# A change to a kernel

A Trainium2 kernel in raw Bass. Each change is traced through the code before it is run; then its result is given, and at the end why.

## The inputs

From the reference program:

~~~python
kernel_name = 'mk_adj_resnorm_d1_adj_r2_a086b0'
_drawn_inputs = setup_inputs
def setup_inputs(seed: int=0):
    np.random.seed(seed)
    _w = jnp.asarray
    def _rec_inputs():
        import jax
        import jax.numpy as jnp
        _gk = jax.random.key(seed)
        x = -0.0005963 + 1.001 * jax.random.normal(jax.random.fold_in(_gk, 1), (2048, 256), jnp.float32)
        _a = jax.random.bernoulli(jax.random.fold_in(_gk, 2), 0.00195312, (2048, 2048))
        _a = jnp.logical_or(_a, jnp.swapaxes(_a, -1, -2))
        _a = jnp.logical_or(_a, jnp.eye(2048, dtype=bool))
        _af = _a.astype(jnp.float32)
        adj = _af
        return (x, adj)
    x, adj = _rec_inputs()
    def _L0_gnn_setup():
        import jax, jax.numpy as jnp
        import numpy as np
        N = 3072
        D_IN = 256
        D_OUT = 256
        DENSITY = 0.005
        key = jax.random.key(seed)
        ks = jax.random.split(key, 12)
        x = jax.random.normal(ks[0], (N, D_IN), dtype=jnp.float32)
        adj_a = (jax.random.uniform(ks[1], (N, N)) < DENSITY).astype(jnp.float32)
        adj_b = (jax.random.uniform(ks[2], (N, N)) < DENSITY).astype(jnp.float32)
        W_sa = jax.random.normal(ks[3], (D_IN, D_OUT), dtype=jnp.float32) * (1.414 / np.sqrt(D_IN + D_OUT))
        a_sa = jax.random.normal(ks[4], (1, 2 * D_OUT), dtype=jnp.float32) * (1.414 / np.sqrt(1 + 2 * D_OUT))
        stdv = 1.0 / np.sqrt(D_OUT)
        W_gcnb = jax.random.uniform(ks[5], (D_IN, D_OUT), minval=-stdv, maxval=stdv, dtype=jnp.float32)
        b_gcnb = jax.random.uniform(ks[6], (D_OUT,), minval=-stdv, maxval=stdv, dtype=jnp.float32)
        s = 1.0 / np.sqrt(2 * D_IN)
        Wa = jax.random.uniform(ks[7], (1, 2 * D_IN), minval=-s, maxval=s, dtype=jnp.float32)
        ba = jax.random.uniform(ks[8], (1,), minval=-s, maxval=s, dtype=jnp.float32)
        Wb = jax.random.uniform(ks[9], (1, 2 * D_IN), minval=-s, maxval=s, dtype=jnp.float32)
        bb = jax.random.uniform(ks[10], (1,), minval=-s, maxval=s, dtype=jnp.float32)
        return {'x': x, 'adj_a': adj_a, 'adj_b': adj_b, 'W_sa': W_sa, 'a_sa': a_sa, 'W_gcnb': W_gcnb, 'b_gcnb': b_gcnb, 'Wa': Wa, 'ba': ba, 'Wb': Wb, 'bb': bb}
    _L0_gnn_all = _L0_gnn_setup()
    _L0_gnn_in = {k: v for k, v in _L0_gnn_all.items() if k in ('W_sa', 'a_sa', 'W_gcnb', 'b_gcnb', 'Wa', 'ba', 'Wb', 'bb')}
    del _L0_gnn_all
    return {'x': x, 'adj': adj, 'L0_gnn_W_sa': _L0_gnn_in['W_sa'], 'L0_gnn_a_sa': _L0_gnn_in['a_sa'], 'L0_gnn_W_gcnb': _L0_gnn_in['W_gcnb'], 'L0_gnn_b_gcnb': _L0_gnn_in['b_gcnb'], 'L0_gnn_Wa': _L0_gnn_in['Wa'], 'L0_gnn_ba': _L0_gnn_in['ba'], 'L0_gnn_Wb': _L0_gnn_in['Wb'], 'L0_gnn_bb': _L0_gnn_in['bb']}
def setup_inputs(seed=0):
    import zlib
    import numpy as np
    out = dict(_drawn_inputs(seed))
    spreads = {}
    factors = {'L0_gnn_a_sa': 2.97, 'L0_gnn_b_gcnb': 8.0, 'L0_gnn_Wa': 2.918}
    for name, (base, spread) in spreads.items():
        noise = np.random.default_rng([zlib.crc32(name.encode()), seed]).standard_normal(out[name].shape)
        drawn = base * np.exp(spread * noise) if base else spread * noise
        out[name] = jnp.asarray(drawn.astype(out[name].dtype))
    for name, factor in factors.items():
        out[name] = (out[name] * factor).astype(out[name].dtype)
    return out
~~~

## The kernel

This version passes the check below. Parts that the changes do not touch are left out, as marked.

~~~python
from contextlib import ExitStack
import concourse.bass as bass
from concourse import mybir
P = 128
ALU = mybir.AluOpType
ACT = mybir.ActivationFunctionType
F32 = mybir.dt.float32
F32R = mybir.dt.float32r
SLOPE = 0.01
EPS_ATTN = 1e-5
EPS_NORM = 1e-5
def gnn_layer(nc, x, adj, W_sa, a_sa, W_gcnb, b_gcnb, Wa, ba, Wb, bb, out):
    N, D = x.shape
    TILES = N // P
    KC = D // P
    QB = 4
    QPT = TILES // QB
    QUADS = TILES * QPT
    GT = 2
    QPG = GT * QPT
    GROUPS = TILES // GT
    BODY_TILES = 2 * GT
    BODY = BODY_TILES * QPT
    TURNS = TILES // BODY_TILES
    LOOK = 4
    PRO = 4
    PRO_TURNS = TILES // PRO
    XR = 2
    C_LR = D
    C_G = D + 2
    C_NBR = C_G + D
    C_OWN = C_NBR + 2
    WC = C_OWN + 2
    HN = D + 2
    GN = D + 2
    with ExitStack() as ctx:
        def sb(name, shape, dt=F32):
            return ctx.enter_context(nc.sbuf_tensor(name, shape, dt))
        def psum(name):
            return ctx.enter_context(nc.psum_tensor(name, [P, 512], F32))
        def sem(name):
            return ctx.enter_context(nc.semaphore(name))
        ident = sb("ident", [P, P])
        ident_r = sb("ident_r", [P, P], F32R)
        w_raw = sb("w_raw", [P, KC, WC])
        w_hi = sb("w_hi", [P, KC, WC], F32R)
        w_lo = sb("w_lo", [P, KC, WC], F32R)
# ... lines 48 to 52 left out
        x_in = sb("x_in", [P, XR, 2, D])
        xT_hi = sb("xT_hi", [P, PRO, D], F32R)
        xT_lo = sb("xT_lo", [P, PRO, D], F32R)
        score_99 = sb("score_99", [P, TILES, 2])
        own_logit = sb("own_logit", [P, TILES, 2])
        node_scale = sb("node_scale", [P, TILES, 1])
        row_eps = sb("row_eps", [P, TILES])
        sl_row = sb("sl_row", [P, N])
        h_hi = sb("h_hi", [P, TILES, HN], F32R)
        h_lo = sb("h_lo", [P, TILES, HN], F32R)
        y_hi = sb("y_hi", [P, TILES, GN], F32R)
        y_lo = sb("y_lo", [P, TILES, GN], F32R)
        adj_in = sb("adj_in", [P, 2, N], F32R)
        expo = sb("expo", [P, 2, TILES, GT * P])
        adjT = sb("adjT", [P, 4, QB * P], F32R)
        e_full = sb("e_full", [P, 2, QB * P])
# ... lines 69 to 77 left out
        tr = [psum(f"tr{i}") for i in range(4)]
        acc_e = [psum(f"acc_e{i}") for i in range(2)]
        acc_g = [psum(f"acc_g{i}") for i in range(2)]
# ... lines 81 to 84 left out
        biases_in = sem("biases_in")
        x_loaded = [sem(f"x_loaded{i}") for i in range(XR)]
        adj_loaded = [sem(f"adj_loaded{i}") for i in range(2)]
        xres_loaded = [sem(f"xres_loaded{i}") for i in range(2)]
        stored = [sem(f"stored{i}") for i in range(BODY_TILES)]
        ident_zero = sem("ident_zero")
        ident_ready = sem("ident_ready")
        ident_r_ready = sem("ident_r_ready")
        zeros_ready = sem("zeros_ready")
        gate_cols_tr = sem("gate_cols_tr")
        score_w = sem("score_w")
# ... lines 96 to 109 left out
        h_lo_ready = sem("h_lo_ready")
# ... lines 111 to 115 left out
        sl_row_ready = sem("sl_row_ready")
        cols_ready = sem("cols_ready")
        row_scale_exp = sem("row_scale_exp")
        expo_arg = sem("expo_arg")
        expo_ready = sem("expo_ready")
        adj_tr = sem("adj_tr")
        adjT_ready = sem("adjT_ready")
        e_ready = sem("e_ready")
        e_hi_ready = sem("e_hi_ready")
# ... lines 125 to 149 left out
        adj_rows = adj.rearrange("(t p) j -> t p j", p=P)
        out_rows = out.rearrange("(t p) d -> t p d", p=P)
        LOADED = 16
        BIASES = 3 * LOADED
        sl_banks = [tr[1], acc_e[1], acc_g[1], acc_e[1]]
        block = ctx.enter_context(nc.Block())
        def exists(it, n):
            return not isinstance(it, int) or BODY * it + n < QUADS
        def has_node_tile(it, s):
            return not isinstance(it, int) or PRO * it + s < TILES
        def run_node_tiles(eng, node_tile):
            for s in range(2):
                node_tile(0, s)
            with eng.Fori(0, PRO_TURNS - 1) as it:
                for s in range(2, 2 + PRO):
                    node_tile(it, s)
        def run_steps(eng, step, head_step):
            for n in range(QPG):
                head_step(n)
            with eng.Fori(0, TURNS - 1) as it:
                for n in range(QPG, QPG + BODY):
                    step(it, n)
            for n in range(QPG, BODY):
                step(TURNS - 1, n)
        @block.sync
        def _(sp):
            nc.sync.dma_start(x_in[:, 0], x_pairs[0]).then_inc(x_loaded[0], 16)
            nc.sync.dma_start(w_raw[:, :, 0:D], W_sa.rearrange("(k p) d -> p k d", p=P)).then_inc(w_sa_in, 16)
            nc.sync.dma_start(a_bcast[:], a_sa[0].partition_broadcast(P)).then_inc(a_in, 16)
            nc.sync.dma_start(w_raw[:, :, C_G:C_G + D],
                              W_gcnb.rearrange("(k p) d -> p k d", p=P)).then_inc(w_gcnb_in, 16)
            nc.sync.dma_start(gate_rows[0:2 * KC, :],
                              Wa.rearrange("o (c p) -> (o c) p", p=P)).then_inc(gate_rows_in, 16)
            nc.sync.dma_start(gate_rows[2 * KC:4 * KC, :],
                              Wb.rearrange("o (c p) -> (o c) p", p=P)).then_inc(gate_rows_in, 16)
            for s in range(1, XR):
                nc.sync.dma_start(x_in[:, s], x_pairs[s]).then_inc(x_loaded[s], 16)
            with sp.Fori(1, TILES // 2 // XR) as it:
                for s in range(XR):
                    sp.wait_ge(xT_tr, 2 * XR * it + 2 * s + 2 - 2 * XR)
                    nc.sync.dma_start(x_in[:, s], x_pairs[XR * it + s]).then_inc(x_loaded[s], 16)
            nc.sync.dma_start(bias_row[:], b_gcnb.partition_broadcast(P)).then_inc(biases_in, 16)
            nc.sync.dma_start(gate_bias[:, 0:1], ba.partition_broadcast(P)).then_inc(biases_in, 16)
            nc.sync.dma_start(gate_bias[:, 1:2], bb.partition_broadcast(P)).then_inc(biases_in, 16)
            for s in range(2):
                nc.sync.dma_start(x_res[:, s], x_rows[s]).then_inc(xres_loaded[s], 16)
            def store_row(t, s):
                sp.wait_ge(out_ready, t + 1)
                nc.sync.dma_start(out_rows[t], row[:, s]).then_inc(stored[s], 16)
            def load_x_res(t, s):
                nc.sync.dma_start(x_res[:, s % 2], x_rows[t]).then_inc(xres_loaded[s % 2], 16)
            with sp.Fori(0, TURNS - 1) as it:
                for s in range(BODY_TILES):
                    store_row(BODY_TILES * it + s, s)
                    load_x_res(BODY_TILES * it + s + 2, s)
            for s in range(BODY_TILES):
                store_row(TILES - BODY_TILES + s, s)
                if s < BODY_TILES - 2:
                    load_x_res(TILES - BODY_TILES + s + 2, s)
            for s in range(BODY_TILES):
                sp.wait_ge(stored[s], LOADED * TURNS)
        @block.gpsimd
        def _(pool):
            nc.gpsimd.memset(ident[:], 0.0).then_inc(ident_zero, 1)
            pool.wait_ge(ident_zero, 1)
            nc.gpsimd.affine_select(out=ident[:], in_=ident[:], compare_op=ALU.not_equal, fill=1.0, base=0,
                                    pattern=[[-1, P]], channel_multiplier=1).then_inc(ident_ready, 1)
            nc.gpsimd.memset(h_hi[:, :, D + 1:D + 2].bitcast(F32), 0.0).then_inc(zeros_ready, 1)
            nc.gpsimd.memset(h_lo[:, :, D + 1:D + 2].bitcast(F32), 0.0).then_inc(zeros_ready, 1)
            nc.gpsimd.memset(norm_consts[:, 0:1], EPS_NORM).then_inc(norm_consts_ready, 1)
            nc.gpsimd.memset(norm_consts[:, 1:2], -0.5).then_inc(norm_consts_ready, 1)
            pool.wait_ge(norm_consts_ready, 2)
            def load_adj(t, s):
                nc.gpsimd.dma_start(adj_in[:, s], adj_rows[t]).then_inc(adj_loaded[s], 16)
            def reload_adj(t, s):
                pool.wait_ge(adj_tr, QPT * t + QPT)
                load_adj(t + 2, s)
            def deviation(t, slot):
                pool.wait_ge(mom_ready, t + 1)
                nc.gpsimd.tensor_tensor(rstd[:, slot], moments[:, slot, 1:2], norm_consts[:, 0:1],
                                        ALU.add).then_inc(var_ready, 1)
                pool.wait_ge(var_ready, t + 1)
                nc.gpsimd.tensor_tensor(rstd[:, slot], rstd[:, slot], norm_consts[:, 1:2],
                                        ALU.pow).then_inc(rstd_ready, 1)
            def normalise(t, s):
                slot = s % 2
                deviation(t, slot)
                pool.wait_ge(rstd_ready, t + 1)
                pool.sem_inc(rstd_seen, 1)
                nc.gpsimd.tensor_scalar(row[:, s], row[:, s], moments[:, slot, 0:1], rstd[:, slot],
                                        ALU.subtract, ALU.mult).then_inc(out_ready, 1)
            pool.wait_ge(w_gcnb_hi, 1)
            nc.gpsimd.tensor_tensor(w_lo[:, :, C_G:C_G + D], w_raw[:, :, C_G:C_G + D],
                                    w_hi[:, :, C_G:C_G + D].bitcast(F32), ALU.subtract).then_inc(w_gcnb_lo, 1)
            pool.wait_ge(x_loaded[0], 2 * LOADED)
            load_adj(0, 0)
            pool.wait_ge(x_loaded[1], 2 * LOADED)
            load_adj(1, 1)
            for s in range(2):
                reload_adj(s, s)
            with pool.Fori(0, TURNS - 1) as it:
                for s in range(BODY_TILES):
                    reload_adj(BODY_TILES * it + s + 2, s % 2)
                    normalise(BODY_TILES * it + s, s)
            for s in range(BODY_TILES - 1):
                normalise(TILES - BODY_TILES + s, s)
            deviation(TILES - 1, (TILES - 1) % 2)
        @block.tensor
        def _(pe):
# ... lines 259 to 267 left out
            def project(it, s):
                pe.wait_ge(xT_hi_ready, PRO * it + s + 1)
                pe.wait_ge(xT_lo_ready, PRO * it + s + 1)
                first_use = isinstance(it, int) and PRO * it + s < 2
                for ps, lo_col, cols, bank_used, done in (
                        (acc_e[s % 2], 0, C_G, h_lo_ready, proj_e_done),
                        (acc_g[s % 2], C_G, WC - C_G, y_lo_ready, proj_g_done)):
                    if not first_use:
                        pe.wait_ge(bank_used, PRO * it + s - 1)
                    if first_use and s == 0 and ps is acc_e[0]:
                        for part in (w_sa_hi, w_sa_lo, score_w_lo):
                            pe.wait_ge(part, 1)
                    if first_use and s == 0 and ps is acc_g[0]:
                        for part in (w_gcnb_hi, w_gcnb_lo, gate_w_lo):
                            pe.wait_ge(part, 1)
                    terms = [(xt, w, k) for k in range(KC) for xt, w in ((xT_hi, w_hi), (xT_hi, w_lo), (xT_lo, w_hi))]
                    for n, (xt, w, k) in enumerate(terms):
                        last = nc.tensor.matmul(ps[:, 0:cols], xt[:, s % PRO, k * P:(k + 1) * P],
                                                w[:, k, lo_col:lo_col + cols],
                                                start=(n == 0), stop=(n == len(terms) - 1))
                    last.then_inc(done, 1)
# ... lines 289 to 291 left out
            pe.wait_ge(gate_rows_in, 2 * LOADED)
            nc.tensor.transpose(tr[3][:, 0:4 * KC], gate_rows[:], ident[0:4 * KC, 0:4 * KC]).then_inc(gate_cols_tr, 1)
            def node_tile(it, s):
                if has_node_tile(it, s + 2):
                    transpose_x(it, s + 2)
                project(it, s)
            run_node_tiles(pe, node_tile)
            def spread_sl(c):
                for b in range(QB):
                    last = nc.tensor.transpose(sl_banks[c][:, b * P:(b + 1) * P],
                                               score_99[:, c * QB + b, 0:1].broadcast_to([P, P]), ident[:])
                last.then_inc(sl_tr, 1)
            def transpose_adj(it, n):
                tile, q = n // QPT, n % QPT
                if q == 0:
                    pe.wait_ge(adj_loaded[tile % 2], (LOADED * (BODY_TILES // 2)) * it + LOADED * (tile // 2 + 1))
                if not (isinstance(it, int) and BODY * it + n < 4):
                    pe.wait_ge(adjT_ready, BODY * it + n - 3)
                for b in range(QB):
                    j = (q * QB + b) * P
                    last = nc.tensor.transpose(tr[n % 4][:, b * P:(b + 1) * P].bitcast(F32R),
                                               adj_in[:, tile % 2, j:j + P], ident_r[:])
                last.then_inc(adj_tr, 1)
            def multiply_adj(it, n):
                tile, q = n // QPT, n % QPT
                ps_g = acc_g[tile % 2]
                if q == 0 and not (isinstance(it, int) and BODY_TILES * it + tile < 2):
                    pe.wait_ge(g_scaled, BODY_TILES * it + tile - 1)
                pe.wait_ge(adjT_ready, BODY * it + n + 1)
                for b in range(QB):
                    j = q * QB + b
                    blk = adjT[:, n % 4, b * P:(b + 1) * P]
                    nc.tensor.matmul(ps_g[:, 0:GN], blk, y_hi[:, j], start=(j == 0), stop=False)
                    last = nc.tensor.matmul(ps_g[:, 0:GN], blk, y_lo[:, j], start=False, stop=(j == TILES - 1))
                last.then_inc(adj_mm_done, 1)
            def multiply_e(it, n):
                tile, q = n // QPT, n % QPT
                ps_e = acc_e[tile % 2]
                if q == 0 and not (isinstance(it, int) and BODY_TILES * it + tile < 2):
                    pe.wait_ge(z_ready, BODY_TILES * it + tile - 1)
                pe.wait_ge(e_hi_ready, BODY * it + n + 1)
                for b in range(QB):
                    j = q * QB + b
                    blk = e_hi[:, n % 4, b * P:(b + 1) * P]
                    nc.tensor.matmul(ps_e[:, 0:HN], blk, h_hi[:, j], start=(j == 0), stop=False)
                    nc.tensor.matmul(ps_e[:, 0:HN], blk, h_lo[:, j], start=False, stop=False)
                pe.wait_ge(e_lo_ready, BODY * it + n + 1)
                for b in range(QB):
                    j = q * QB + b
                    last = nc.tensor.matmul(ps_e[:, 0:HN], e_lo[:, n % 4, b * P:(b + 1) * P], h_hi[:, j],
                                            start=False, stop=(j == TILES - 1))
                last.then_inc(mm_done, 1)
            pe.wait_ge(h_lo_ready, QB)
            spread_sl(0)
            pe.wait_ge(ident_r_ready, 1)
            transpose_adj(0, 0)
            project(PRO_TURNS - 1, PRO - 2)
            pe.wait_ge(sl_row_ready, 1)
            transpose_adj(0, 1)
            project(PRO_TURNS - 1, PRO - 1)
            for n in range(2, LOOK):
                transpose_adj(0, n)
            pe.wait_ge(y_lo_ready, TILES - 1)
            for n in range(QPT - 1):
                multiply_adj(0, n)
            pe.wait_ge(h_lo_ready, TILES)
            spread_sl(1)
            pe.wait_ge(y_lo_ready, TILES)
            multiply_adj(0, QPT - 1)
            spread_sl(2)
            pe.wait_ge(zeros_ready, 2)
            pe.wait_ge(scale_col_lo, 1)
            def head_step(n):
                transpose_adj(0, n + LOOK)
                if n == 2:
                    pe.wait_ge(sl_row_ready, 2)
                    spread_sl(3)
                if n == QPT - 1:
                    pe.wait_ge(sl_row_ready, 3)
                if n == QPT:
                    pe.wait_ge(sl_row_ready, TILES // QB)
                if n >= QPT - 1:
                    multiply_adj(0, n + 1)
                multiply_e(0, n)
            def step(it, n):
                if exists(it, n + LOOK):
                    transpose_adj(it, n + LOOK)
                if exists(it, n + 1):
                    multiply_adj(it, n + 1)
                multiply_e(it, n)
            run_steps(pe, step, head_step)
        @block.scalar
        def _(act):
            act.wait_ge(ident_ready, 1)
            nc.scalar.copy(ident_r[:], ident[:]).then_inc(ident_r_ready, 1)
            def split_x(it, s):
                act.wait_ge(xT_tr, PRO * it + s + 1)
                if not (isinstance(it, int) and PRO * it + s < PRO):
                    act.wait_ge(proj_g_done, PRO * it + s - PRO + 1)
                nc.scalar.copy(xT_hi[:, s % PRO], tr[s % PRO][:, 0:D]).then_inc(xT_hi_ready, 1)
            def take_h(it, s):
                t = PRO * it + s
                act.wait_ge(proj_e_done, PRO * it + s + 1)
                nc.scalar.activation(node_scale[:, bass.ds(t, 1), :], acc_e[s % 2][:, C_LR + 1:C_LR + 2].unsqueeze(1),
                                     ACT.Exp, scale=-SLOPE).then_inc(node_scale_ready, 1)
                act.wait_ge(node_scale_ready, PRO * it + s + 1)
                nc.scalar.mul(h_hi[:, bass.ds(t, 1), 0:D], acc_e[s % 2][:, 0:D].unsqueeze(1),
                              node_scale[:, bass.ds(t, 1), 0]).then_inc(h_hi_ready, 1)
            def take_y(it, s):
                act.wait_ge(proj_g_done, PRO * it + s + 1)
                nc.scalar.copy(y_hi[:, bass.ds(PRO * it + s, 1), :],
                               acc_g[s % 2][:, 0:GN].unsqueeze(1)).then_inc(y_hi_ready, 1)
            def node_tile(it, s):
                take_h(it, s)
                split_x(it, s + 2)
                take_y(it, s)
            split_x(0, 0)
            act.wait_ge(w_sa_in, LOADED)
            nc.scalar.copy(w_hi[:, :, 0:D], w_raw[:, :, 0:D]).then_inc(w_sa_hi, 1)
            split_x(0, 1)
            act.wait_ge(w_gcnb_in, LOADED)
            nc.scalar.copy(w_hi[:, :, C_G:C_G + D], w_raw[:, :, C_G:C_G + D]).then_inc(w_gcnb_hi, 1)
            run_node_tiles(act, node_tile)
            def take_sl(c):
                act.wait_ge(sl_tr, c + 1)
                nc.scalar.copy(sl_row[:, c * QB * P:(c + 1) * QB * P], sl_banks[c][:]).then_inc(sl_row_ready, 1)
            def exponentiate(it, grp, q):
                act.wait_ge(expo_arg, 4 * QPT * it + 2 * (QPT * grp + q) + 2)
                buf = expo[:, grp % 2, QB * q:QB * (q + 1), :]
                nc.scalar.activation(buf, buf, ACT.Exp, scale=-1.0).then_inc(expo_ready, 1)
            def copy_adjT(it, n):
                act.wait_ge(adj_tr, BODY * it + n + 1)
                if not (isinstance(it, int) and BODY * it + n < 4):
                    act.wait_ge(adj_mm_done, BODY * it + n - 3)
                nc.scalar.copy(adjT[:, n % 4], tr[n % 4][:]).then_inc(adjT_ready, 1)
            def round_e(it, n):
                act.wait_ge(e_ready, BODY * it + n + 1)
                if not (isinstance(it, int) and BODY * it + n < 4):
                    act.wait_ge(mm_done, BODY * it + n - 3)
                nc.scalar.copy(e_hi[:, n % 4], e_full[:, n % 2]).then_inc(e_hi_ready, 1)
            def tanh_gates(it, tile):
                slot = tile % 2
                act.wait_ge(logit_ready, BODY_TILES * it + tile + 1)
                nc.scalar.activation(gates[:, slot, 0:2], gates[:, slot, 0:2], ACT.Tanh,
                                     scale=0.5).then_inc(gate_tanh, 1)
            def scale_g(it, tile):
                slot = tile % 2
                act.wait_ge(gate_ready, BODY_TILES * it + tile + 1)
                if not (isinstance(it, int) and BODY_TILES * it + tile < BODY_TILES):
                    act.wait_ge(stored[tile % BODY_TILES], LOADED * it + LOADED * (tile // BODY_TILES))
                nc.scalar.mul(row[:, tile % BODY_TILES], acc_g[slot][:, 0:D], gates[:, slot, 1:2]).then_inc(g_scaled, 1)
            def tanh_z(it, tile):
                act.wait_ge(z_ready, BODY_TILES * it + tile + 1)
                r = row[:, tile % BODY_TILES]
                nc.scalar.activation(r, r, ACT.Tanh, scale=0.5).then_inc(z_tanh, 1)
            take_sl(0)
            copy_adjT(0, 0)
            take_h(PRO_TURNS - 1, PRO - 2)
            take_y(PRO_TURNS - 1, PRO - 2)
            copy_adjT(0, 1)
            take_h(PRO_TURNS - 1, PRO - 1)
            nc.scalar.copy(h_hi[:, :, D], node_scale[:, :, 0]).then_inc(scale_col_hi, 1)
            exponentiate(0, 0, 0)
            take_y(PRO_TURNS - 1, PRO - 1)
            copy_adjT(0, 2)
            copy_adjT(0, 3)
            round_e(0, 0)
            exponentiate(0, 0, 1)
            exponentiate(0, 0, 2)
            round_e(0, 1)
            take_sl(1)
            def step(it, n):
                if exists(it, n + 3) and not (isinstance(it, int) and BODY * it + n == 0):
                    copy_adjT(it, n + 3)
                if exists(it, n + 2):
                    round_e(it, n + 2)
                if n % 2 == 1 and exists(it, n + QPG):
                    exponentiate(it, n // QPG + 1, n % QPG // 2)
                tile, k = n // QPT, n % QPT
                if k == 0 and tile > 1:
                    tanh_z(it, tile - 2)
                if k == 0 and tile > 0:
                    tanh_gates(it, tile - 1)
                if k == 2 and tile > 0:
                    scale_g(it, tile - 1)
            def head_step(n):
                if n == 0:
                    exponentiate(0, 0, 3)
                step(0, n)
                if n in (0, 2):
                    take_sl(2 + n // 2)
                if n == 0:
                    nc.scalar.activation(row_eps[:], score_99[:, :, 0], ACT.Exp,
                                         scale=SLOPE / (1.0 - SLOPE)).then_inc(row_scale_exp, 1)
            run_steps(act, step, head_step)
            tanh_z(TURNS - 1, BODY_TILES - 2)
            tanh_gates(TURNS - 1, BODY_TILES - 1)
# ... lines 489 to 491 left out
        def _(dve):
            def split_x(it, s):
                dve.wait_ge(xT_hi_ready, PRO * it + s + 1)
                nc.vector.tensor_tensor(xT_lo[:, s % PRO], tr[s % PRO][:, 0:D], xT_hi[:, s % PRO].bitcast(F32),
                                        ALU.subtract).then_inc(xT_lo_ready, 1)
            def take_h(it, s):
                t = PRO * it + s
                dve.wait_ge(h_hi_ready, PRO * it + s + 1)
                nc.vector.tensor_scalar(score_99[:, bass.ds(t, 1), :], acc_e[s % 2][:, C_LR:C_LR + 2].unsqueeze(1),
                                        1.0 - SLOPE, None, ALU.mult)
                nc.vector.scalar_tensor_tensor(out=h_lo[:, bass.ds(t, 1), 0:D],
                                               in0=acc_e[s % 2][:, 0:D].unsqueeze(1),
                                               scalar=node_scale[:, bass.ds(t, 1), 0],
                                               in1=h_hi[:, bass.ds(t, 1), 0:D].bitcast(F32),
                                               op0=ALU.mult, op1=ALU.subtract).then_inc(h_lo_ready, 1)
            def take_y(it, s):
                t = PRO * it + s
                dve.wait_ge(y_hi_ready, PRO * it + s + 1)
                nc.vector.tensor_copy(own_logit[:, bass.ds(t, 1), :], acc_g[s % 2][:, GN:GN + 2].unsqueeze(1))
                nc.vector.tensor_tensor(y_lo[:, bass.ds(t, 1), :], acc_g[s % 2][:, 0:GN].unsqueeze(1),
                                        y_hi[:, bass.ds(t, 1), :].bitcast(F32), ALU.subtract).then_inc(y_lo_ready, 1)
            def node_tile(it, s):
                take_h(it, s)
                split_x(it, s + 2)
                take_y(it, s)
# ... lines 517 to 532 left out
            dve.wait_ge(gate_cols_tr, 1)
            nc.vector.tensor_copy(gate_w_hi, gate_cols).then_inc(small_hi, 1)
            dve.wait_ge(small_hi, 2)
            nc.vector.tensor_tensor(w_lo[:, :, C_LR:C_G], w_raw[:, :, C_LR:C_G], w_hi[:, :, C_LR:C_G].bitcast(F32),
                                    ALU.subtract).then_inc(score_w_lo, 1)
            nc.vector.tensor_tensor(w_lo[:, :, C_NBR:C_NBR + 4].rearrange("p k (o b) -> p k o b", o=2),
                                    gate_cols, gate_w_hi.bitcast(F32), ALU.subtract).then_inc(gate_w_lo, 1)
            split_x(0, 1)
            run_node_tiles(dve, node_tile)
            def exponents(it, grp, pair):
                start = (BODY_TILES * P) * it + GT * P * grp
                for j in (2 * pair, 2 * pair + 1):
                    last = nc.vector.tensor_scalar(expo[:, grp % 2, j], sl_row[:, bass.ds(start, GT * P)],
                                                   score_99[:, j, 1:2], 0.0, ALU.add, ALU.max)
                last.then_inc(expo_arg, 1)
            def mask_e(it, n):
                tile, q, grp = n // QPT, n % QPT, n // QPG
                dve.wait_ge(adjT_ready, BODY * it + n + 1)
                dve.wait_ge(expo_ready, 2 * QPT * it + QPT * grp + q + 1)
                if not (isinstance(it, int) and BODY * it + n < 2):
                    dve.wait_ge(e_lo_ready, BODY * it + n - 1)
                nc.vector.scalar_tensor_tensor(
                    out=e_full[:, n % 2].rearrange("p (b i) -> p b i", b=QB),
                    in0=adjT[:, n % 4].bitcast(F32).rearrange("p (b i) -> p b i", b=QB), scalar=0.0,
                    in1=expo[:, grp % 2, q * QB:(q + 1) * QB, (tile % GT) * P:(tile % GT + 1) * P],
                    op0=ALU.not_equal, op1=ALU.mult).then_inc(e_ready, 1)
            def rest_e(it, n):
                dve.wait_ge(e_hi_ready, BODY * it + n + 1)
                nc.vector.tensor_tensor(e_lo[:, n % 4], e_full[:, n % 2], e_hi[:, n % 4].bitcast(F32),
                                        ALU.subtract).then_inc(e_lo_ready, 1)
            def add_logits(it, tile):
                slot = tile % 2
                dve.wait_ge(adj_mm_done, BODY * it + QPT * (tile + 1))
                nc.vector.tensor_tensor(gates[:, slot, 0:2].unsqueeze(1), acc_g[slot][:, D:D + 2].unsqueeze(1),
                                        own_logit[:, bass.ds(BODY_TILES * it + tile, 1), :],
                                        ALU.add).then_inc(logit_ready, 1)
# ... lines 569 to 596 left out
            def add_residual(it, tile):
                slot, done = tile % 2, BODY_TILES * it + tile + 1
                r = row[:, tile % BODY_TILES]
                dve.wait_ge(z_tanh, done)
                dve.wait_ge(xres_loaded[slot], (LOADED * BODY_TILES // 2) * it + LOADED * (tile // 2 + 1))
                nc.vector.scalar_tensor_tensor(out=r, in0=r, scalar=0.5, in1=x_res[:, slot],
                                               op0=ALU.mult, op1=ALU.add).then_inc(y_ready, 1)
                dve.wait_ge(y_ready, done)
                nc.vector.bn_stats(stats[:, slot], r).then_inc(stats_ready, 1)
                dve.wait_ge(stats_ready, done)
                dve.sem_inc(stats_seen, 1)
                nc.vector.bn_aggr(moments[:, slot], stats[:, slot]).then_inc(mom_ready, 1)
            def first_exponents(q):
                for pair in (2 * q, 2 * q + 1):
                    exponents(0, 0, pair)
            dve.wait_ge(h_lo_ready, TILES - 2)
            dve.wait_ge(sl_row_ready, 1)
            first_exponents(0)
            take_h(PRO_TURNS - 1, PRO - 2)
            take_y(PRO_TURNS - 1, PRO - 2)
            take_h(PRO_TURNS - 1, PRO - 1)
            dve.wait_ge(scale_col_hi, 1)
            nc.vector.tensor_tensor(h_lo[:, :, D], node_scale[:, :, 0], h_hi[:, :, D].bitcast(F32),
                                    ALU.subtract).then_inc(scale_col_lo, 1)
            first_exponents(1)
            take_y(PRO_TURNS - 1, PRO - 1)
            mask_e(0, 0)
            first_exponents(2)
            rest_e(0, 0)
            mask_e(0, 1)
            dve.wait_ge(h_lo_ready, TILES)
            first_exponents(3)
            rest_e(0, 1)
            mask_e(0, 2)
            def step(it, n):
                if exists(it, n + QPG):
                    dve.wait_ge(e_ready, BODY * it + n + 3)
                    exponents(it, n // QPG + 1, n % QPG)
                if exists(it, n + 3):
                    mask_e(it, n + 3)
                if exists(it, n + 2):
                    rest_e(it, n + 2)
                tile, k = n // QPT, n % QPT
                if k == 1 and tile > 0:
                    make_gates(it, tile - 1)
                if k == 1 and tile > 1:
                    add_residual(it, tile - 2)
                if k == 2 and tile > 0:
                    make_coef(it, tile - 1)
                if k == 3 and tile > 0:
                    add_bias(it, tile - 1)
                    add_attention(it, tile - 1)
                if k == 3:
                    add_logits(it, tile)
            def head_step(n):
                if n == 2:
                    dve.wait_ge(y_lo_ready, TILES)
                    dve.wait_ge(biases_in, BIASES)
                    for b in range(2):
                        nc.vector.tensor_scalar(own_logit[:, :, b], own_logit[:, :, b], gate_bias[:, b:b + 1], None,
                                                ALU.add).then_inc(cols_ready, 1)
                    dve.wait_ge(row_scale_exp, 1)
                    nc.vector.tensor_scalar(row_eps[:], row_eps[:], EPS_ATTN, None, ALU.mult).then_inc(cols_ready, 1)
                if n == 3:
                    dve.wait_ge(cols_ready, 3)
                if n == QPG - 1:
                    dve.wait_ge(sl_row_ready, TILES // QB)
                step(0, n)
            run_steps(dve, step, head_step)
            add_residual(TURNS - 1, BODY_TILES - 2)
# ... lines 667 to 676 left out
_INS = ['x', 'adj', 'L0_gnn_W_sa', 'L0_gnn_a_sa', 'L0_gnn_W_gcnb', 'L0_gnn_b_gcnb',
        'L0_gnn_Wa', 'L0_gnn_ba', 'L0_gnn_Wb', 'L0_gnn_bb']
_OUTS = [((2048, 256), 'float32')]
def kernel(**inputs):
# ... lines 681 to 686 left out
    for name in _INS:
        a = _np.ascontiguousarray(inputs[name])
        arrays[f"in_{name}_dram"] = a
        args.append(nc.dram_tensor(f"in_{name}_dram", a.shape, _mybir.dt.from_np(a.dtype), kind="ExternalInput").ap())
    for i, (shape, dtype) in enumerate(_OUTS):
        dt = _mybir.dt.from_np(_np.dtype(dtype))
        args.append(nc.dram_tensor(f"out_{i}_dram", shape, dt, kind="ExternalOutput").ap())
# ... lines 694 to 697 left out
~~~

## The check

Each version is built for the chip and then run in the instruction-level simulator with its race detector on. The run must end, and the outputs must be finite and agree with the reference within bounds. A version can fail by a data race, a semaphore race, a deadlock, NaN or inf, wrong values, a read of memory that it has not written, or a refusal by the build. The simulator fills memory that was never written with NaN and refuses most reads of bytes that still belong to an earlier tile. The race detector takes semaphore waits and drains, with what follows from them, as order. Queue order serves between TensorE's matmuls and transposes, except in the row-tile case below; on another engine it does not order a compute instruction's write after an earlier compute instruction's read, whatever the distance. It also counts as data races, when nothing orders them, two engines on one PSUM bank and 32-partition quadrant, reads included; two matmuls from different row tiles of one tiling mode into one bank and quadrant; and two Pool instructions in which different Q7 cores both read or both write the same 16 partitions, the cores being counted from each operand's start partition. A wait on an engine's compute instruction covers its earlier compute instructions. Most reads of SBUF or PSUM bytes last written under another tensor's name are refused, padding included.

## Change 1, to the kernel above

~~~diff
--- before.py
+++ after.py
@@ -6,6 +6,7 @@
 ACT = mybir.ActivationFunctionType
 F32 = mybir.dt.float32
 F32R = mybir.dt.float32r
+BF16 = mybir.dt.bfloat16
 SLOPE = 0.01
 EPS_ATTN = 1e-5
 EPS_NORM = 1e-5
@@ -22,7 +23,6 @@
     BODY_TILES = 2 * GT
     BODY = BODY_TILES * QPT
     TURNS = TILES // BODY_TILES
-    LOOK = 4
     PRO = 4
     PRO_TURNS = TILES // PRO
     XR = 2
@@ -41,7 +41,6 @@
         def sem(name):
             return ctx.enter_context(nc.semaphore(name))
         ident = sb("ident", [P, P])
-        ident_r = sb("ident_r", [P, P], F32R)
         w_raw = sb("w_raw", [P, KC, WC])
         w_hi = sb("w_hi", [P, KC, WC], F32R)
         w_lo = sb("w_lo", [P, KC, WC], F32R)
@@ -53,7 +52,7 @@
         x_in = sb("x_in", [P, XR, 2, D])
         xT_hi = sb("xT_hi", [P, PRO, D], F32R)
         xT_lo = sb("xT_lo", [P, PRO, D], F32R)
-        score_99 = sb("score_99", [P, TILES, 2])
+        score_n99 = sb("score_n99", [P, TILES, 2])
         own_logit = sb("own_logit", [P, TILES, 2])
         node_scale = sb("node_scale", [P, TILES, 1])
         row_eps = sb("row_eps", [P, TILES])
@@ -62,7 +61,8 @@
         h_lo = sb("h_lo", [P, TILES, HN], F32R)
         y_hi = sb("y_hi", [P, TILES, GN], F32R)
         y_lo = sb("y_lo", [P, TILES, GN], F32R)
-        adj_in = sb("adj_in", [P, 2, N], F32R)
+        adj_in = sb("adj_in", [P, 2, N], BF16)
+        adj_turned = sb("adj_turned", [P, 2, TILES, P], BF16)
         expo = sb("expo", [P, 2, TILES, GT * P])
         adjT = sb("adjT", [P, 4, QB * P], F32R)
         e_full = sb("e_full", [P, 2, QB * P])
@@ -85,11 +85,12 @@
         biases_in = sem("biases_in")
         x_loaded = [sem(f"x_loaded{i}") for i in range(XR)]
         adj_loaded = [sem(f"adj_loaded{i}") for i in range(2)]
+        turn_seen = sem("turn_seen")
+        turned = [sem(f"turned{i}") for i in range(2)]
         xres_loaded = [sem(f"xres_loaded{i}") for i in range(2)]
         stored = [sem(f"stored{i}") for i in range(BODY_TILES)]
         ident_zero = sem("ident_zero")
         ident_ready = sem("ident_ready")
-        ident_r_ready = sem("ident_r_ready")
         zeros_ready = sem("zeros_ready")
         gate_cols_tr = sem("gate_cols_tr")
         score_w = sem("score_w")
@@ -116,9 +117,7 @@
         sl_row_ready = sem("sl_row_ready")
         cols_ready = sem("cols_ready")
         row_scale_exp = sem("row_scale_exp")
-        expo_arg = sem("expo_arg")
         expo_ready = sem("expo_ready")
-        adj_tr = sem("adj_tr")
         adjT_ready = sem("adjT_ready")
         e_ready = sem("e_ready")
         e_hi_ready = sem("e_hi_ready")
@@ -151,7 +150,6 @@
         out_rows = out.rearrange("(t p) d -> t p d", p=P)
         LOADED = 16
         BIASES = 3 * LOADED
-        sl_banks = [tr[1], acc_e[1], acc_g[1], acc_e[1]]
         block = ctx.enter_context(nc.Block())
         def exists(it, n):
             return not isinstance(it, int) or BODY * it + n < QUADS
@@ -193,6 +191,15 @@
             nc.sync.dma_start(gate_bias[:, 1:2], bb.partition_broadcast(P)).then_inc(biases_in, 16)
             for s in range(2):
                 nc.sync.dma_start(x_res[:, s], x_rows[s]).then_inc(xres_loaded[s], 16)
+            def turn_adj(it, s):
+                sp.wait_ge(adj_loaded[s % 2], LOADED * (BODY_TILES // 2) * it + LOADED * (s // 2 + 1))
+                sp.sem_inc(turn_seen, 1)
+                if not (isinstance(it, int) and BODY_TILES * it + s < 2):
+                    sp.wait_ge(adjT_ready, BODY * it + QPT * (s - 1))
+                    sp.sem_inc(turn_seen, 1)
+                nc.sync.dma_start_transpose(adj_turned[:, s % 2], adj_in[:, s % 2]).then_inc(turned[s % 2], 16)
+            for s in range(BODY_TILES):
+                turn_adj(0, s)
             def store_row(t, s):
                 sp.wait_ge(out_ready, t + 1)
                 nc.sync.dma_start(out_rows[t], row[:, s]).then_inc(stored[s], 16)
@@ -200,6 +207,7 @@
                 nc.sync.dma_start(x_res[:, s % 2], x_rows[t]).then_inc(xres_loaded[s % 2], 16)
             with sp.Fori(0, TURNS - 1) as it:
                 for s in range(BODY_TILES):
+                    turn_adj(it, s + BODY_TILES)
                     store_row(BODY_TILES * it + s, s)
                     load_x_res(BODY_TILES * it + s + 2, s)
             for s in range(BODY_TILES):
@@ -219,11 +227,11 @@
             nc.gpsimd.memset(norm_consts[:, 0:1], EPS_NORM).then_inc(norm_consts_ready, 1)
             nc.gpsimd.memset(norm_consts[:, 1:2], -0.5).then_inc(norm_consts_ready, 1)
             pool.wait_ge(norm_consts_ready, 2)
-            def load_adj(t, s):
-                nc.gpsimd.dma_start(adj_in[:, s], adj_rows[t]).then_inc(adj_loaded[s], 16)
-            def reload_adj(t, s):
-                pool.wait_ge(adj_tr, QPT * t + QPT)
-                load_adj(t + 2, s)
+            def load_adj(it, s):
+                t = BODY_TILES * it + s
+                if not (isinstance(it, int) and t < 2):
+                    pool.wait_ge(turned[s % 2], LOADED * (BODY_TILES // 2) * it + LOADED * (s // 2))
+                nc.gpsimd.dma_start(adj_in[:, s % 2], adj_rows[t]).then_inc(adj_loaded[s % 2], 16)
             def deviation(t, slot):
                 pool.wait_ge(mom_ready, t + 1)
                 nc.gpsimd.tensor_tensor(rstd[:, slot], moments[:, slot, 1:2], norm_consts[:, 0:1],
@@ -244,12 +252,12 @@
             pool.wait_ge(x_loaded[0], 2 * LOADED)
             load_adj(0, 0)
             pool.wait_ge(x_loaded[1], 2 * LOADED)
-            load_adj(1, 1)
-            for s in range(2):
-                reload_adj(s, s)
+            load_adj(0, 1)
+            for s in range(2, BODY_TILES):
+                load_adj(0, s)
             with pool.Fori(0, TURNS - 1) as it:
                 for s in range(BODY_TILES):
-                    reload_adj(BODY_TILES * it + s + 2, s % 2)
+                    load_adj(it, s + BODY_TILES)
                     normalise(BODY_TILES * it + s, s)
             for s in range(BODY_TILES - 1):
                 normalise(TILES - BODY_TILES + s, s)
@@ -298,20 +306,9 @@
             run_node_tiles(pe, node_tile)
             def spread_sl(c):
                 for b in range(QB):
-                    last = nc.tensor.transpose(sl_banks[c][:, b * P:(b + 1) * P],
-                                               score_99[:, c * QB + b, 0:1].broadcast_to([P, P]), ident[:])
+                    last = nc.tensor.transpose(tr[c][:, b * P:(b + 1) * P],
+                                               score_n99[:, c * QB + b, 0:1].broadcast_to([P, P]), ident[:])
                 last.then_inc(sl_tr, 1)
-            def transpose_adj(it, n):
-                tile, q = n // QPT, n % QPT
-                if q == 0:
-                    pe.wait_ge(adj_loaded[tile % 2], (LOADED * (BODY_TILES // 2)) * it + LOADED * (tile // 2 + 1))
-                if not (isinstance(it, int) and BODY * it + n < 4):
-                    pe.wait_ge(adjT_ready, BODY * it + n - 3)
-                for b in range(QB):
-                    j = (q * QB + b) * P
-                    last = nc.tensor.transpose(tr[n % 4][:, b * P:(b + 1) * P].bitcast(F32R),
-                                               adj_in[:, tile % 2, j:j + P], ident_r[:])
-                last.then_inc(adj_tr, 1)
             def multiply_adj(it, n):
                 tile, q = n // QPT, n % QPT
                 ps_g = acc_g[tile % 2]
@@ -343,47 +340,29 @@
                 last.then_inc(mm_done, 1)
             pe.wait_ge(h_lo_ready, QB)
             spread_sl(0)
-            pe.wait_ge(ident_r_ready, 1)
-            transpose_adj(0, 0)
             project(PRO_TURNS - 1, PRO - 2)
-            pe.wait_ge(sl_row_ready, 1)
-            transpose_adj(0, 1)
             project(PRO_TURNS - 1, PRO - 1)
-            for n in range(2, LOOK):
-                transpose_adj(0, n)
             pe.wait_ge(y_lo_ready, TILES - 1)
             for n in range(QPT - 1):
                 multiply_adj(0, n)
             pe.wait_ge(h_lo_ready, TILES)
-            spread_sl(1)
+            for c in range(1, TILES // QB):
+                spread_sl(c)
             pe.wait_ge(y_lo_ready, TILES)
             multiply_adj(0, QPT - 1)
-            spread_sl(2)
             pe.wait_ge(zeros_ready, 2)
             pe.wait_ge(scale_col_lo, 1)
             def head_step(n):
-                transpose_adj(0, n + LOOK)
-                if n == 2:
-                    pe.wait_ge(sl_row_ready, 2)
-                    spread_sl(3)
-                if n == QPT - 1:
-                    pe.wait_ge(sl_row_ready, 3)
-                if n == QPT:
-                    pe.wait_ge(sl_row_ready, TILES // QB)
                 if n >= QPT - 1:
                     multiply_adj(0, n + 1)
                 multiply_e(0, n)
             def step(it, n):
-                if exists(it, n + LOOK):
-                    transpose_adj(it, n + LOOK)
                 if exists(it, n + 1):
                     multiply_adj(it, n + 1)
                 multiply_e(it, n)
             run_steps(pe, step, head_step)
         @block.scalar
         def _(act):
-            act.wait_ge(ident_ready, 1)
-            nc.scalar.copy(ident_r[:], ident[:]).then_inc(ident_r_ready, 1)
             def split_x(it, s):
                 act.wait_ge(xT_tr, PRO * it + s + 1)
                 if not (isinstance(it, int) and PRO * it + s < PRO):
@@ -414,16 +393,21 @@
             run_node_tiles(act, node_tile)
             def take_sl(c):
                 act.wait_ge(sl_tr, c + 1)
-                nc.scalar.copy(sl_row[:, c * QB * P:(c + 1) * QB * P], sl_banks[c][:]).then_inc(sl_row_ready, 1)
-            def exponentiate(it, grp, q):
-                act.wait_ge(expo_arg, 4 * QPT * it + 2 * (QPT * grp + q) + 2)
-                buf = expo[:, grp % 2, QB * q:QB * (q + 1), :]
-                nc.scalar.activation(buf, buf, ACT.Exp, scale=-1.0).then_inc(expo_ready, 1)
+                nc.scalar.copy(sl_row[:, c * QB * P:(c + 1) * QB * P], tr[c][:]).then_inc(sl_row_ready, 1)
+            def exponentiate(it, grp, pair):
+                start = (BODY_TILES * P) * it + GT * P * grp
+                for j in (2 * pair, 2 * pair + 1):
+                    last = nc.scalar.activation(expo[:, grp % 2, j], sl_row[:, bass.ds(start, GT * P)], ACT.Exp,
+                                                bias=score_n99[:, j, 1:2])
+                last.then_inc(expo_ready, 1)
             def copy_adjT(it, n):
-                act.wait_ge(adj_tr, BODY * it + n + 1)
+                tile, q = n // QPT, n % QPT
+                if q == 0:
+                    act.wait_ge(turned[tile % 2], LOADED * (BODY_TILES // 2) * it + LOADED * (tile // 2 + 1))
                 if not (isinstance(it, int) and BODY * it + n < 4):
                     act.wait_ge(adj_mm_done, BODY * it + n - 3)
-                nc.scalar.copy(adjT[:, n % 4], tr[n % 4][:]).then_inc(adjT_ready, 1)
+                nc.scalar.copy(adjT[:, n % 4].rearrange("p (b i) -> p b i", b=QB),
+                               adj_turned[:, tile % 2, q * QB:(q + 1) * QB]).then_inc(adjT_ready, 1)
             def round_e(it, n):
                 act.wait_ge(e_ready, BODY * it + n + 1)
                 if not (isinstance(it, int) and BODY * it + n < 4):
@@ -444,29 +428,36 @@
                 act.wait_ge(z_ready, BODY_TILES * it + tile + 1)
                 r = row[:, tile % BODY_TILES]
                 nc.scalar.activation(r, r, ACT.Tanh, scale=0.5).then_inc(z_tanh, 1)
+            def first_exponentials(q):
+                for pair in (2 * q, 2 * q + 1):
+                    exponentiate(0, 0, pair)
+            act.wait_ge(h_lo_ready, TILES - 2)
             take_sl(0)
+            act.wait_ge(sl_row_ready, 1)
             copy_adjT(0, 0)
             take_h(PRO_TURNS - 1, PRO - 2)
             take_y(PRO_TURNS - 1, PRO - 2)
             copy_adjT(0, 1)
             take_h(PRO_TURNS - 1, PRO - 1)
             nc.scalar.copy(h_hi[:, :, D], node_scale[:, :, 0]).then_inc(scale_col_hi, 1)
-            exponentiate(0, 0, 0)
+            first_exponentials(0)
             take_y(PRO_TURNS - 1, PRO - 1)
             copy_adjT(0, 2)
+            round_e(0, 0)
+            first_exponentials(1)
             copy_adjT(0, 3)
-            round_e(0, 0)
-            exponentiate(0, 0, 1)
-            exponentiate(0, 0, 2)
             round_e(0, 1)
+            first_exponentials(2)
+            act.wait_ge(h_lo_ready, TILES)
+            first_exponentials(3)
             take_sl(1)
             def step(it, n):
                 if exists(it, n + 3) and not (isinstance(it, int) and BODY * it + n == 0):
                     copy_adjT(it, n + 3)
                 if exists(it, n + 2):
                     round_e(it, n + 2)
-                if n % 2 == 1 and exists(it, n + QPG):
-                    exponentiate(it, n // QPG + 1, n % QPG // 2)
+                if exists(it, n + QPG):
+                    exponentiate(it, n // QPG + 1, n % QPG)
                 tile, k = n // QPT, n % QPT
                 if k == 0 and tile > 1:
                     tanh_z(it, tile - 2)
@@ -475,14 +466,14 @@
                 if k == 2 and tile > 0:
                     scale_g(it, tile - 1)
             def head_step(n):
-                if n == 0:
-                    exponentiate(0, 0, 3)
                 step(0, n)
                 if n in (0, 2):
                     take_sl(2 + n // 2)
                 if n == 0:
-                    nc.scalar.activation(row_eps[:], score_99[:, :, 0], ACT.Exp,
-                                         scale=SLOPE / (1.0 - SLOPE)).then_inc(row_scale_exp, 1)
+                    nc.scalar.activation(row_eps[:], score_n99[:, :, 0], ACT.Exp,
+                                         scale=-SLOPE / (1.0 - SLOPE)).then_inc(row_scale_exp, 1)
+                if n == QPG - 1:
+                    act.wait_ge(sl_row_ready, TILES // QB)
             run_steps(act, step, head_step)
             tanh_z(TURNS - 1, BODY_TILES - 2)
             tanh_gates(TURNS - 1, BODY_TILES - 1)
@@ -497,8 +488,8 @@
             def take_h(it, s):
                 t = PRO * it + s
                 dve.wait_ge(h_hi_ready, PRO * it + s + 1)
-                nc.vector.tensor_scalar(score_99[:, bass.ds(t, 1), :], acc_e[s % 2][:, C_LR:C_LR + 2].unsqueeze(1),
-                                        1.0 - SLOPE, None, ALU.mult)
+                nc.vector.tensor_scalar(score_n99[:, bass.ds(t, 1), :], acc_e[s % 2][:, C_LR:C_LR + 2].unsqueeze(1),
+                                        SLOPE - 1.0, None, ALU.mult)
                 nc.vector.scalar_tensor_tensor(out=h_lo[:, bass.ds(t, 1), 0:D],
                                                in0=acc_e[s % 2][:, 0:D].unsqueeze(1),
                                                scalar=node_scale[:, bass.ds(t, 1), 0],
@@ -539,23 +530,17 @@
                                     gate_cols, gate_w_hi.bitcast(F32), ALU.subtract).then_inc(gate_w_lo, 1)
             split_x(0, 1)
             run_node_tiles(dve, node_tile)
-            def exponents(it, grp, pair):
-                start = (BODY_TILES * P) * it + GT * P * grp
-                for j in (2 * pair, 2 * pair + 1):
-                    last = nc.vector.tensor_scalar(expo[:, grp % 2, j], sl_row[:, bass.ds(start, GT * P)],
-                                                   score_99[:, j, 1:2], 0.0, ALU.add, ALU.max)
-                last.then_inc(expo_arg, 1)
             def mask_e(it, n):
                 tile, q, grp = n // QPT, n % QPT, n // QPG
                 dve.wait_ge(adjT_ready, BODY * it + n + 1)
-                dve.wait_ge(expo_ready, 2 * QPT * it + QPT * grp + q + 1)
+                dve.wait_ge(expo_ready, 4 * QPT * it + 2 * QPT * grp + 2 * q + 2)
                 if not (isinstance(it, int) and BODY * it + n < 2):
                     dve.wait_ge(e_lo_ready, BODY * it + n - 1)
                 nc.vector.scalar_tensor_tensor(
                     out=e_full[:, n % 2].rearrange("p (b i) -> p b i", b=QB),
                     in0=adjT[:, n % 4].bitcast(F32).rearrange("p (b i) -> p b i", b=QB), scalar=0.0,
                     in1=expo[:, grp % 2, q * QB:(q + 1) * QB, (tile % GT) * P:(tile % GT + 1) * P],
-                    op0=ALU.not_equal, op1=ALU.mult).then_inc(e_ready, 1)
+                    op0=ALU.not_equal, op1=ALU.min).then_inc(e_ready, 1)
             def rest_e(it, n):
                 dve.wait_ge(e_hi_ready, BODY * it + n + 1)
                 nc.vector.tensor_tensor(e_lo[:, n % 4], e_full[:, n % 2], e_hi[:, n % 4].bitcast(F32),
@@ -606,32 +591,19 @@
                 dve.wait_ge(stats_ready, done)
                 dve.sem_inc(stats_seen, 1)
                 nc.vector.bn_aggr(moments[:, slot], stats[:, slot]).then_inc(mom_ready, 1)
-            def first_exponents(q):
-                for pair in (2 * q, 2 * q + 1):
-                    exponents(0, 0, pair)
-            dve.wait_ge(h_lo_ready, TILES - 2)
-            dve.wait_ge(sl_row_ready, 1)
-            first_exponents(0)
             take_h(PRO_TURNS - 1, PRO - 2)
             take_y(PRO_TURNS - 1, PRO - 2)
             take_h(PRO_TURNS - 1, PRO - 1)
             dve.wait_ge(scale_col_hi, 1)
             nc.vector.tensor_tensor(h_lo[:, :, D], node_scale[:, :, 0], h_hi[:, :, D].bitcast(F32),
                                     ALU.subtract).then_inc(scale_col_lo, 1)
-            first_exponents(1)
+            mask_e(0, 0)
             take_y(PRO_TURNS - 1, PRO - 1)
-            mask_e(0, 0)
-            first_exponents(2)
             rest_e(0, 0)
             mask_e(0, 1)
-            dve.wait_ge(h_lo_ready, TILES)
-            first_exponents(3)
             rest_e(0, 1)
             mask_e(0, 2)
             def step(it, n):
-                if exists(it, n + QPG):
-                    dve.wait_ge(e_ready, BODY * it + n + 3)
-                    exponents(it, n // QPG + 1, n % QPG)
                 if exists(it, n + 3):
                     mask_e(it, n + 3)
                 if exists(it, n + 2):
@@ -659,8 +631,6 @@
                     nc.vector.tensor_scalar(row_eps[:], row_eps[:], EPS_ATTN, None, ALU.mult).then_inc(cols_ready, 1)
                 if n == 3:
                     dve.wait_ge(cols_ready, 3)
-                if n == QPG - 1:
-                    dve.wait_ge(sl_row_ready, TILES // QB)
                 step(0, n)
             run_steps(dve, step, head_step)
             add_residual(TURNS - 1, BODY_TILES - 2)
~~~

### Trace

1. Hunks in order.
   - Constants and declarations: `BF16` is added; `LOOK`, `ident_r` and `sl_banks` go; `score_99` becomes `score_n99`; `adj_in` becomes BF16; `adj_turned` [P,2,16,P] BF16 is added.
   - Semaphores: `ident_r_ready`, `expo_arg` and `adj_tr` go; `turn_seen` and `turned[0..1]` come.
   - SP: `turn_adj` issues a DMA transpose from `adj_in` to `adj_turned`, four before the loop and one per store inside it.
   - Pool: `load_adj` casts and waits on `turned`.
   - PE: `transpose_adj` goes; `spread_sl` writes `tr[c]`.
   - ACT: `exponentiate` computes `expo` from `sl_row` with a bias; `copy_adjT` reads `adj_turned`.
   - DVE: the scores are scaled by `SLOPE - 1.0`; `exponents` goes; `mask_e` uses `min` and a new `expo_ready` count.
   - Sizes: TILES 16, QPT 4, QPG 8, BODY 16, BODY_TILES 4, TURNS 4, QUADS 64.

2. Space and legality. `adj_in` drops from 16384 to 8192 bytes per partition, `adj_turned` adds 8192, and `ident_r` frees 512, so SBUF does not grow. The semaphore total is level, three out and three in. The Pool DMA casts float32 to bf16, which the Trainium skill's DMA page allows only from GpSimd; here it is there. The transpose is issued from SP, has a 2-byte dtype, 128 partitions and an SBUF destination, as that page requires. All transposes come from one queue, so its two-stream corruption does not arise. Values of 0 and 1 are exact in bf16.

3. Transposed layout. `copy_adjT` takes `adj_turned[:, tile % 2, q * QB:(q + 1) * QB]` as [P,4,128] into the (b i) view of `adjT`. The old path put the transpose of columns `(q*QB+b)*P` at block b. The natural block-wise result of transposing [128,2048] into [128,16,128] is the same placement.

4. Can a load overwrite `adj_in` before its transpose has read it? Tile 2 waits `turned[0]` >= 16, which tile 0's transpose gives. In the loop, it=0, s=0 loads tile 4 after 0+16*2=32, the transposes of tiles 0 and 2. The last trip, it=2, s=3, loads tile 15 after 64+16*3=112=7*16, the transposes of tiles 1 to 13 in slot 1. The wait `pool.wait_ge(turned[s % 2], ...)` closes it.

5. Is the transpose ordered with its load and with readers of the old slot? Tile 2 waits `adj_loaded[0]` >= 32 and `adjT_ready` >= 4, which is quads 0 to 3, all of tile 0. At it=1, s=0 the tile is 8: `adj_loaded[0]` >= 32+48=80=5*16, and `adjT_ready` >= 16+12=28, through tile 6. At the last, tile 15: 64+16*4=128=8*16 and 32+24=56, through tile 13. Both directions hold. Could two DMAs fill one count? Tile t+2's transpose needs ACT's copies of tile t, which follow ACT's wait on `turned`; its load needs tile t turned. Only one DMA per semaphore is in flight.

6. `copy_adjT` counts: n=0 waits 16 on `turned[0]`; n=4 waits 16 on `turned[1]`; in the loop n+3=24, tile 6, it=1 waits 32+64=96=6*16, tile 10. Overwriting `adjT[n % 4]` needs PE's quad n-4 (`adj_mm_done` n-3) and DVE's `mask_e(n-4)`. For quad 4 at step 1, `round_e(0, 1)` waited e_ready 2 and step 0 waited 3, so mask 0 is done. The same lag continues.

7. Does SP's mix of transposes and stores deadlock? The prelude ends with tile 3 waiting for `adjT_ready` 8, made at ACT step 4. No earlier ACT step needs a store: `scale_g` waits on `stored` only from tile 4. The biases and `x_res` loads are issued before. Then tile 4 waits for 12, made at step 9 at the latest (n+3=11 is step 8), and store 0 follows DVE's `add_residual` at step 9. ACT needs tile 4 turned at step 13 and tile 5 at step 17; tile 5 sits behind store 0. Pool loads tile 4 before `normalise` of 0, and tile 5 waits for tile 3, turned in the prelude. Tile 6's load needs tile 4 turned, which SP issues before store 0. The chain moves on.

8. Start-up waits. ACT waits h_lo_ready 14, then `sl_tr` 1. PE's `spread_sl(0)` precedes `project` of 14, needing only h_lo_ready 4. PE then wants `adjT_ready` 3 before the other spreads; ACT reaches `copy_adjT(0, 2)` after `take_y` of 15, which needs only the projections. DVE `mask_e(0, 0)` needs `expo_ready` 2, given by `first_exponentials(0)` before ACT's `take_y` of 15. `round_e(0, 0)` needs that mask; mask 1 needs count 4, mask 2 count 6, mask 3 count 8, each supplied in turn. ACT waits h_lo_ready 16, which DVE's `take_h` of 15 gives before `mask_e(0, 0)`. No cycle.

9. PSUM banks. `tr[0]` last held x tile 12 and PE has projected through 13, waiting `xT_lo_ready` 14, so both readers of `tr[0]` are done. `spread_sl(1..3)` follow `project` of 15, which waits for 16, freeing `tr[1..3]`. Each `tr[c]` is then used once, so PE's dropped `sl_row_ready` waits have nothing left to protect. `acc_e` and `acc_g` remain covered by h_lo_ready 16 and y_lo_ready 15 and 16. Any use of these banks in `transpose_x` is partly unseen.

10. `expo` ordering. Each pair adds 1, so group g, quad q needs 8g+2q+2; the code has 16it+8grp+2q+2. Overwriting group g-1's buffer at step n>=8g comes after `round_e(it, n + 2)`, which waits `e_ready` n+3, beyond mask 8g-1. In the last loop trip, it=2, n=23: group 3, start 1024+768=1792, end 2048. The drain steps have 48+8+8=64, so no extra call.

11. Inputs to `exponentiate`. ACT reads its own `sl_row`: chunk 0 after `act.wait_ge(sl_row_ready, 1)`; group 1 still reads columns 256 to 511; group 2 starts at step 8 after the wait for 4 at n=7. Bias columns through 13 are covered by h_lo_ready 14, while columns 14 and 15 are read only in `first_exponentials(3)`, after the wait for 16.

12. Arithmetic. `expo` is now exp(-0.99(s_i+s_j)); min with the 0/1 mask gives exp(-max(arg,0)) on edges and 0 elsewhere. Could it overflow? Scores have a spread of about 3, their sum about 4, so exponents near 20 are extreme, far under 88. `row_eps` gets -SLOPE/(1-SLOPE) times -0.99s, the same SLOPE*s.

13. Removed DVE waits: the old e_ready n+3 self-wait is replaced in effect by `rest_e`, whose e_hi_ready n+3 follows ACT's wait on the same mask, ahead of the gate work. The bodies of `make_gates`, `make_coef`, `add_bias` and `add_attention` are partly left out.

14. No fault has been found. The riskiest access is the transpose into `adj_turned`, closed by `sp.wait_ge(adjT_ready, BODY * it + QPT * (s - 1))`. Remaining doubt lies in the builder's acceptance of this 3-D transpose form. The forecast is a pass.

Verdict before the run: it passes the check (chance of passing: 82 in 100).

### Result

The version passed the check.

## Why change 1 passed

A near version deadlocked:

~~~text
DeadlockException: Deadlock detected!
simulate(): machine quiescent with 40 timeline(s) still parked — deadlock:
  core 0 I-1540: parked on SemWait { wait: SyncWait { sync_type: semaphore, id: 111, ant_name: Some("turned1"), wait_mode: sem_ge_imm, wait_value: Some(16), wait_reg: None }, receive_overhead_ns: 4 }
  core 0 I-2099: parked on SemWait { wait: SyncWait { sync_type: semaphore, id: 147, ant_name: Some("adjT_ready"), wait_mode: sem_ge_imm, wait_value: Some(5), wait_reg: None }, receive_overhead_ns: 11 }
[cut]
~~~

From that version to this one:

~~~diff
--- before.py
+++ after.py
@@ -253,5 +253,5 @@
             load_adj(0, 0)
             pool.wait_ge(x_loaded[1], 2 * LOADED)
-            load_adj(1, 1)
+            load_adj(0, 1)
             for s in range(2, BODY_TILES):
                 load_adj(0, s)
~~~

The easiest place to break is the changed meaning of `load_adj`'s first argument: before it was a tile, now it is a trip, with `t = BODY_TILES * it + s`. `load_adj(0, 1)` gives t = 1, so `if not (isinstance(it, int) and t < 2)` skips the wait and tile 1 is loaded at once.

In the near version `load_adj(1, 1)` gives t = 5, and Pool must first pass `pool.wait_ge(turned[s % 2], ...)` at 32*1 + 16*0 = 32. Tile 1 has not been loaded, so SP's `turn_adj(0, 1)` waits for `adj_loaded[1]` to reach 16 and `turned[1]` stays 0.

The message shows a park on `turned1` >= 16, which fits ACT's `copy_adjT(0, 4)`, and one on `adjT_ready` >= 5, likely DVE's `mask_e(0, 4)` or PE's `multiply_adj(0, 4)`. Pool's own park is likely in the cut part. The rule comes from the code: a load that waits for a transpose must not be the load which that transpose needs.

Later loads keep the order: `load_adj(0, 3)` waits `turned[1]` >= 16, which tile 1 supplies, and `load_adj(0, 5)` waits 32, which tile 3 supplies.

On a chip. No chip run of this version is shown, and a pass in the simulator leaves that open.

The trace in hindsight. The forecast was right. Step 4 counts the loads' waits on `turned`, and steps 7 (the SP, Pool and ACT chain) and 8 (the start-up waits) carry the deadlock question, but none of them runs the first slot-1 call `load_adj(0, 1)`, where the near version broke; its skipped wait was assumed.

Step 11 is false: columns 14 and 15 "are read only in `first_exponentials(3)`". Pair 7 of every later group reads them too, at step 7 for group 1, and the `row_eps` activation reads `score_n99[:, :, 0]` for all 16 tiles; all follow the h_lo_ready 16 wait.

The pass settles step 14's doubt about the transpose form for this build and the simulator. Steps 9 and 13 leaned partly on left-out lines.

To carry over. When a helper's argument changes from a tile to a trip index, evaluate every call for its tile, slot and wait value, the first call on each buffer slot above all: that one must not wait for a transpose which itself needs the load.
